# A change to a kernel

A Trainium2 kernel in raw Bass for eight cores. Each change is traced through the code before it is run; then its result is given, and at the end why.

## The inputs

The reference program's inputs, by name, type and shape, before any split over the cores:

~~~text
L0_attn_a_x: float32 [8, 2048, 1024]
L0_attn_a_Wq: float32 [1024, 1024]
L0_attn_a_Wk: float32 [1024, 1024]
L0_attn_a_Wv: float32 [1024, 1024]
L0_attn_b_norm1_w: float32 [1024]
L0_attn_b_Wq: float32 [1024, 1024]
L0_attn_b_Wk: float32 [1024, 1024]
L0_attn_b_Wv: float32 [1024, 1024]
L0_attn_b_beta_w: float32 [1024, 1]
L0_attn_b_beta_b: float32 [1]
L0_attn_b_Wo: float32 [1024, 1024]
L0_attn_b_alpha_logit: float32 [1024]
L0_attn_b_norm2_w: float32 [1024]
L0_attn_b_w_gate: float32 [1024, 2048]
L0_attn_b_w_up: float32 [1024, 2048]
L0_attn_b_w_down: float32 [2048, 1024]
L0_ffn_w_router: float32 [1024]
L0_ffn_W1: float32 [1024, 4096]
L0_ffn_b1: float32 [4096]
L0_ffn_W2: float32 [4096, 1024]
L0_ffn_b2: float32 [1024]
~~~

## The kernel

This version passes the check below. Parts that the changes do not touch are left out, as marked.

~~~python
import numpy as np
import ml_dtypes
from contextlib import ExitStack
import concourse.bass as bass
import concourse.mybir as mybir
from concourse.bass_utils import run_bass_kernel_spmd
F32 = mybir.dt.float32
BF16 = mybir.dt.bfloat16
I32 = mybir.dt.int32
AF = mybir.ActivationFunctionType
ALU = mybir.AluOpType
AX = mybir.AxisListType.X
BF = ml_dtypes.bfloat16
P = 128
B = 8
T = 2048
D = 1024
HID = 2048
FF = 4096
GAMMA = 0.96875
C2 = 256
NT = T // P
# ... lines 23 to 33 stand in the diff
    c['ident16'] = np.eye(P, dtype=np.float32).astype(BF)
    c['ident32'] = np.eye(P, dtype=np.float32)
    c['ones32'] = np.ones((P, P), dtype=np.float32)
    jj = np.arange(P)[:, None]
    ii = np.arange(P)[None, :]
    c['mask_jle'] = (jj <= ii).astype(np.float32).astype(BF)
    c['mask_gt'] = (jj > ii).astype(np.float32).astype(BF)
    c['mask_jlt'] = (jj < ii).astype(np.float32).astype(BF)
    c['ones16'] = np.ones((P, 1), dtype=np.float32).astype(BF)
    tok = np.arange(P)[:, None] + P * np.arange(NT)[None, :]
    c['nlater'] = (T - 1 - tok).astype(np.float32)
    c['tokbig'] = (2 * T + tok).astype(np.float32)
    c['lane16'] = np.tile(np.arange(P, dtype=np.float32), (P, 1)).astype(BF)
    perm = np.zeros((P, 32), dtype=np.float32)
    perm[:, 0:8] = np.arange(8)
    perm[:, 8:15] = P * np.arange(1, 8)
    perm[:, 15:31] = P * np.arange(NT)
    perm[:, 31] = np.arange(P)
# ... lines 52 to 59 stand in the diff
    [('ab_m_lst', 3)],
# ... lines 61 to 68 stand in the diff
    [('a_wvdiag', 1), ('ab_asig', 1), ('ab_m_htr', 16)],
    [('a_wvmm', 1), ('ab_hem', 16), ('ab_m_hev', 16)],
    [('a_ld0', 128), ('ab_htr', 16), ('ab_m_rstd', 4)],
    [('a_ld1', 128), ('ab_hev', 16), ('ab_m_ms', 5)],
# ... lines 73 to 79 left out
    [('a_ownln', 16), ('ab_kev', 32)],
    [('a_owntr', 16), ('ab_dgmm', 4)],
    [('a_ownev', 16), ('ab_ssv', 1)],
    [('a_qmm', 16), ('ab_P0', 4)],
# ... lines 84 to 92 stand in the diff
    [('a_mmm', 16), ('ab_invCe', 24)],
    [('a_scan', 16), ('ab_MT', 1)],
    [('a_dots', 12)],
    [('a_prod', 14), ('ab_tmm0', 36)],
# ... lines 97 to 100 left out
    [('a_xlast', 32)],
# ... lines 102 to 187 left out
    [('ab_xst3', 16)],
    [('zrow', 16)],
    [('v0_ldw1', 64), ('v1_ldw1', 64)],
    [('v0_ldw2', 64), ('v1_ldw2', 64)],
    [('v0_ldw2b', 16)],
    [('v0_ldr', 16), ('v1_ldr', 16)],
    [('v0_ldb2', 16), ('v1_ldb2', 16)],
    [('ld_c', 224)],
    [('ld_fb1', 16)],
    [('ab_m_pow', 1)],
]
class Mem:
    def __init__(self, nc, es):
        self.nc = nc
        self.es = es
    def sb(self, name, shape, dtype):
        return self.es.enter_context(self.nc.sbuf_tensor(name, list(shape), dtype))
    def ps(self, name, shape, dtype=F32):
        return self.es.enter_context(self.nc.psum_tensor(name, list(shape), dtype))
# ... lines 207 to 213 stand in the diff
    cD = {}
    for nm, arr in consts.items():
        dt = BF16 if arr.dtype == BF else F32
        cD[nm] = nc.dram_tensor('c_' + nm, list(arr.shape), dt, kind='ExternalInput').ap()
    out = nc.dram_tensor('out', [T, D], F32, kind='ExternalOutput').ap()
    sel_dram = nc.dram_tensor('sel_dram', [T, SELW // 2], F32)
    y_dram = nc.dram_tensor('y_dram', [T, D], F32)
    upd_dram = nc.dram_tensor('upd_dram', [T // 2 + 1, D], F32)
    cD['zrow'] = nc.dram_tensor('c_zrow', [1, D], F32, kind='ExternalInput').ap()
# ... lines 223 to 231 stand in the diff
    for line in SIGNALS:
        h = b.es.enter_context(nc.semaphore(line[0][0]))
        base = 0
# ... lines 235 to 237 left out
    def sem(name):
        return handles[name]
    def at(name, count):
        return bases[name] + count
# ... lines 242 to 246 left out
    x_tok = b.sb('x_tok', (P, NT * D), F32)
    cS = {}
    for nm, arr in consts.items():
        dt = BF16 if arr.dtype == BF else F32
        cS[nm] = b.sb('cs_' + nm, arr.shape, dt)
# ... lines 252 to 260 left out
    w_sel = b.sb('w_sel', (P, 8), F32)
    fb1_s = b.sb('fb1_s', (P, FF // P), F32)
    mv = b.sb('a_mv', (P, 2 * B * NT), F32)
# ... lines 264 to 276 stand in the diff
    arena = (nc.sbuf_base + 31) // 32 * 32
    def at_kib(name, shape, dtype, kib):
        return nc.alloc_sbuf_tensor_at(name, list(shape), dtype, offset=arena + int(kib * 1024))
# ... lines 280 to 305 left out
    def stage_psum(name):
        es_ps = ExitStack()
        pa = [es_ps.enter_context(nc.psum_tensor(f'{name}_a{i}', [P, 512], F32)) for i in range(6)]
        pr = es_ps.enter_context(nc.psum_tensor(f'{name}_r', [P, 1024], F32))
        es_ps.close()
# ... lines 311 to 314 left out
    def center_router(v, r_bc):
        v.tensor_reduce(out=m_red[:, 0:1], in_=r_bc[:, :], axis=AX, op=ALU.add)
# ... lines 317 to 321 left out
    def router_dot_tile(v, inv, tt, i):
        ii = v.scalar_tensor_tensor(out=dot_scrs[inv][i % 2], in0=x_tok[:, tt * D:(tt + 1) * D], scalar=1.0, in1=r_bcs[inv][:, :],
                                    op0=ALU.mult, op1=ALU.mult, accum_out=m_dot[:, tt:tt + 1])
# ... lines 325 to 327 left out
    def emit_attn_a():
        wv32 = at_kib('wv32', (P, ND * D), F32, 0)
# ... lines 330 to 332 left out
        x_last = at_kib('x_last', (P, 2 * D), F32, 48)
        ring = at_kib('ring', (P, 2 * NSLOT * D), F32, 48)
        wvd = at_kib('wvd', (P, D), F32, 32)
        s_fm = at_kib('s_fm', (P, 2 * T), F32, 32)
        decay = at_kib('decay', (P, T), F32, 100)
        wvs_bc = at_kib('wvs_bc', (P, D), F32, 112)
        ownln = at_kib('ownln', (P, D), BF16, 116)
# ... lines 340 to 354 stand in the diff
        es_ps.close()
        y_fm3 = y_fm[:, :].rearrange('p (dt t) -> p dt t', dt=ND)
        def x_tile(n):
            slot = n % (2 * NSLOT)
# ... lines 359 to 396 stand in the diff
            g.reg_mov(bc2_reg, T - 1)
            g.reg_mov(bcz_reg, T // 2)
            for nm in consts:
                g.dma_start(out=cS[nm][:, :], in_=cD[nm]).then_inc(sem('ld_c'), 16)
# ... lines 401 to 419 stand in the diff
            g.dma_start(out=r_bcs[0][:, :], in_=wD['f_router'][0, :].partition_broadcast(P)).then_inc(sem('v0_ldr'), 16)
            g.dma_start(out=b2_bcs[0][:, :], in_=wD['fb2'][0, :].partition_broadcast(P)).then_inc(sem('v0_ldb2'), 16)
            g.dma_start(out=fb1_s[:, :], in_=wD['fb1']).then_inc(sem('ld_fb1'), 16)
            def state_product(c, side):
                tt = c + side * (NT // 2)
                sc = s_fm[:, (c % 2) * T:(c % 2 + 1) * T]
                g.tensor_tensor(out=x_tok[:, tt * D:(tt + 1) * D], in0=x_tok[:, tt * D:(tt + 1) * D],
                                in1=sc[:, side::2], op=ALU.mult).then_inc(sem('a_prod'), 1)
            def add_x(i):
                c, side = divmod(i, 2)
                tt = c + side * (NT // 2)
# ... lines 431 to 437 stand in the diff
                for side in range(2):
                    if c + side >= 2:
                        g.wait_ge(sem('a_dots'), at('a_dots', 2 * (c - 1) + side))
                    state_product(c, side)
                    add_x(2 * c + side)
            g.wait_ge(sem('a_mmm'), at('a_mmm', 2 * ND))
            fill_rows(g, 0)
            g.wait_ge(sem('a_xsum'), at('a_xsum', 2))
            g.dma_start(out=mod_buf[0]['w1'][:, :].rearrange('p (k n) -> p k n', k=ND),
# ... lines 447 to 508 stand in the diff
                c, side = divmod(i, 2)
                tt = c + side * (NT // 2)
                if i >= NT - 2:
# ... lines 512 to 516 left out
                s.activation(out=scr_s[:, 0:D], in_=x_tok[:, tt * D:(tt + 1) * D], func=AF.Identity, scale=1.0 / (32.0 * D),
                             accum_out=ag2[:, 2 * tt:2 * tt + 1])
                s.drain()
                s.activation(out=scr_s[:, D:2 * D], in_=x_tok[:, tt * D:(tt + 1) * D], func=AF.Square, scale=-1.0 / 32.0,
                             bias=ag2[:, 2 * tt:2 * tt + 1], accum_out=ag2[:, 2 * tt + 1:2 * tt + 2]).then_inc(sem('a_tstat'), 1)
        @blk.tensor
        def attn_a_tensor(t):
            t.wait_ge(sem('ld_c'), at('ld_c', total('ld_c')))
            t.wait_ge(sem('a_wvdiag'), at('a_wvdiag', 1))
            for dt in range(ND):
                ii = t.matmul(qps[:, dt * P:(dt + 1) * P], lhsT=cS['ones32'][:, :], rhs=wvd[:, dt * P:(dt + 1) * P],
# ... lines 528 to 552 stand in the diff
                if tt == 0:
                    t.wait_ge(sem('a_wq'), at('a_wq', 16))
                    t.wait_ge(sem('a_coef'), at('a_coef', 1))
                else:
                    t.wait_ge(sem('a_qev'), at('a_qev', tt))
                t.wait_ge(sem('a_ownev'), at('a_ownev', tt + 1))
                for h in range(2):
                    for dt in range(ND):
                        ii = t.matmul(qps[:, h * 512:(h + 1) * 512], lhsT=ownfm[:, dt * P:(dt + 1) * P],
                                      rhs=wq16[:, dt * D + h * 512:dt * D + (h + 1) * 512],
                                      start=(dt == 0), stop=(dt == ND - 1))
# ... lines 564 to 584 stand in the diff
                        ii = t.matmul(mps[c % 2][:, nq * 512:(nq + 1) * 512], lhsT=wk16[:, dt * D + c * P:dt * D + (c + 1) * P],
                                      rhs=y_fm[:, dt * T + nq * 512:dt * T + (nq + 1) * 512],
                                      start=(dt == 0), stop=(dt == ND - 1))
# ... lines 588 to 591 left out
            t.wait_ge(sem('a_yev'), at('a_yev', NT - 1))
            k_products(0, (0, 1)).then_inc(sem('a_mmm'), 1)
            k_products(0, (2,))
            t.wait_ge(sem('a_yev'), at('a_yev', NT))
            k_products(0, (3,)).then_inc(sem('a_mmm'), 1)
            t.wait_ge(sem('a_qev'), at('a_qev', NT))
            for c in range(1, ND):
                if c >= 2:
                    t.wait_ge(sem('a_scan'), at('a_scan', 2 * (c - 1)))
                k_products(c, (0, 1)).then_inc(sem('a_mmm'), 1)
# ... lines 602 to 672 stand in the diff
                ii = v.tensor_scalar(out=wvd[:, dt * P:(dt + 1) * P], in0=cS['ident32'][:, :], scalar1=wvs_col[:, dt:dt + 1],
                                     scalar2=None, op0=ALU.mult)
            ii.then_inc(sem('a_wvdiag'), 1)
            v.wait_ge(sem('a_wvmm'), at('a_wvmm', 1))
            v.tensor_reduce(out=wvs_mean, in_=qps[:, :], axis=AX, op=ALU.add)
# ... lines 678 to 694 stand in the diff
            v.memset(decay[:, 0:2], 0.0)
            v.memset(decay[:, 2:HT + 2], GAMMA)
            v.drain()
            def router_dot(i):
                c, side = divmod(i, 2)
                tt = c + side * (NT // 2)
# ... lines 701 to 719 left out
            v.wait_ge(sem('a_xlast'), at('a_xlast', 32))
            for side in range(2):
                tt = ND - 1 + side * (NT // 2)
                v.tensor_tensor(out=x_tok[:, tt * D:(tt + 1) * D], in0=x_tok[:, tt * D:(tt + 1) * D],
                                in1=s_fm[:, T + side:2 * T:2], op=ALU.mult)
                v.drain()
                v.tensor_tensor(out=x_tok[:, tt * D:(tt + 1) * D], in0=x_tok[:, tt * D:(tt + 1) * D],
                                in1=x_last[:, side * D:(side + 1) * D], op=ALU.add).then_inc(sem('a_xsum'), 1)
# ... lines 728 to 732 left out
    def xn_block(s, tb):
# ... lines 734 to 739 left out
        for tt in range(4 * tb, 4 * tb + 4):
            s.activation(out=rows[:, tt % 4 * SELW:tt % 4 * SELW + D], in_=x_tok[:, tt * D:(tt + 1) * D], func=AF.Identity,
                         scale=st['rstd'][:, tt:tt + 1], bias=st['nmr'][:, tt:tt + 1]).then_inc(sem('v1_xn'), 1)
# ... lines 743 to 778 left out
        for tt in range(lo, hi):
# ... lines 780 to 786 left out
    def norm_sqrt(s, g):
        lo, hi = NORM_GROUPS[g]
        s.wait_ge(sem('ab_rec'), at('ab_rec', g + 1))
        s.activation(out=ab_sq8[:, 2 * lo:2 * hi], in_=ab_rec8[:, 2 * lo:2 * hi], func=AF.Sqrt).then_inc(sem('ab_sq'), 1)
# ... lines 791 to 812 left out
    def h_evict(v, tt):
        v.wait_ge(sem('ab_htr'), at('ab_htr', tt + 1))
        sb, tl = divmod(tt, 4)
        v.tensor_tensor(out=h_fm[:, sb * 4096:(sb + 1) * 4096].rearrange('p (dt t) -> p dt t', dt=ND)[:, :, tl * P:(tl + 1) * P],
                        in0=htr[tt % 2][:, :].rearrange('p (dt t) -> p dt t', dt=ND),
                        in1=n1w.unsqueeze(2).to_broadcast([P, ND, P]), op=ALU.mult).then_inc(sem('ab_hev'), 1)
    def emit_mod(inv):
# ... lines 820 to 843 left out
        es_ps = ExitStack()
# ... lines 845 to 849 left out
        es_ps = ExitStack()
# ... lines 851 to 854 left out
        def mod_gpsimd(g):
# ... lines 856 to 862 left out
            g.dma_start(out=w2[:, :].rearrange('p (k n) -> p k n', k=ND),
                        in_=wD['fW2'].rearrange('(k p) n -> p k n', p=P)[:, 0:ND, :]).then_inc(sem(V + 'ldw2'), 16)
            for q in range(1, NQ4):
                g.wait_ge(sem(V + 'h1mm'), at(V + 'h1mm', up0[q]))
                g.dma_start(out=w1[:, :].rearrange('p (k n) -> p k n', k=ND),
                            in_=wD['fW1'].rearrange('(k p) n -> p k n', p=P)[:, :, q * D:(q + 1) * D]).then_inc(sem(V + 'ldw1'), 16)
                if inv == 0 and q == 3:
                    for h in range(2):
                        g.wait_ge(sem(V + 'h2mm'), at(V + 'h2mm', 40 + 8 * h))
                        g.dma_start(out=w2[:, :].rearrange('p (k n) -> p k n', k=ND)[:, :, h * 512:(h + 1) * 512],
                                    in_=wD['fW2'].rearrange('(k p) n -> p k n', p=P)[:, q * ND:(q + 1) * ND, h * 512:(h + 1) * 512]).then_inc(sem((V + 'ldw2', V + 'ldw2b')[h]), 16)
                else:
                    g.wait_ge(sem(V + 'h2mm'), at(V + 'h2mm', 16 * q))
                    g.dma_start(out=w2[:, :].rearrange('p (k n) -> p k n', k=ND),
                                in_=wD['fW2'].rearrange('(k p) n -> p k n', p=P)[:, q * ND:(q + 1) * ND, :]).then_inc(sem(V + 'ldw2'), 16)
                if inv == 0 and q == 1:
                    g.dma_start(out=bwk[:, :].rearrange('p (k n) -> p k n', k=ND), in_=wD['bWk'].rearrange('(k p) n -> p k n', p=P)).then_inc(sem('ab_wk_ld'), 16)
                    g.dma_start(out=n1w, in_=wD['b_n1']).then_inc(sem('ab_vecs'), 16)
                    g.dma_start(out=n2w, in_=wD['b_n2']).then_inc(sem('ab_vecs'), 16)
                    g.dma_start(out=alph, in_=wD['b_alpha']).then_inc(sem('ab_vecs'), 16)
                    g.dma_start(out=btw, in_=wD['b_betaw']).then_inc(sem('ab_vecs'), 16)
                    g.dma_start(out=swv_tmp[0:1, 0:1], in_=wD['b_betab']).then_inc(sem('ab_vecs'), 16)
                if inv == 0 and q == 2:
                    g.wait_ge(sem(V + 'h2ev'), at(V + 'h2ev', 16))
                    g.dma_start(out=bwv[:, :].rearrange('p (k n) -> p k n', k=ND), in_=wD['bWv'].rearrange('(k p) n -> p k n', p=P)).then_inc(sem('ab_wv_ld'), 16)
# ... lines 888 to 908 left out
        def mod_sync(s):
# ... lines 910 to 915 left out
            if inv == 0:
                for rt in range(8):
# ... lines 918 to 920 left out
                    s.dma_start(out=upd_dram.ap()[1 + rt * P:1 + (rt + 1) * P, :], in_=acc[:, rt * D:(rt + 1) * D]).then_inc(sem(V + f'upd{rt % 2}'), 16)
# ... lines 922 to 930 left out
        def mod_vector(v):
# ... lines 932 to 953 left out
            def rank_step(J):
# ... lines 955 to 957 left out
                c0 = J % 2 * T
# ... lines 959 to 965 left out
            def rank_late():
# ... lines 967 to 971 left out
                for J in range(NT - 4, NT):
                    jl = J - (NT - 4)
                    ii = v.scalar_tensor_tensor(out=cmp_[:, (4 * jl + jl) * P:(4 * jl + jl + 1) * P], in0=bc[:, J * P:(J + 1) * P],
                                                scalar=m_score[:, J:J + 1], in1=cS['mask_gt'][:, :], op0=ALU.is_ge, op1=ALU.mult,
                                                accum_out=m_a2[:, J:J + 1])
# ... lines 977 to 1081 left out
        def mod_scalar(s):
# ... lines 1083 to 1092 left out
            for tt in range(NT if inv == 0 else 0):
                s.activation(out=xn[:, tt * SELW:tt * SELW + D], in_=x_tok[:, tt * D:(tt + 1) * D], func=AF.Identity,
                             scale=st['rstd'][:, tt:tt + 1], bias=st['nmr'][:, tt:tt + 1]).then_inc(sem(V + 'xn'), 1)
            for tt in range(NT):
                s.activation(out=x_tok[:, tt * D:(tt + 1) * D], in_=x_tok[:, tt * D:(tt + 1) * D], func=AF.Identity,
                             scale=st['rstd1'][:, tt:tt + 1], bias=st['nmr'][:, tt:tt + 1]).then_inc(sem(V + 'xln'), 1)
            s.wait_ge(sem('ld_fb1'), at('ld_fb1', 16))
            for q, u, ft, r0, w in ((q, u, *unit) for q in range(NQ4) for u, unit in enumerate(ups[q])):
# ... lines 1101 to 1107 left out
                s.activation(out=h1q[:, ft * D + r0:ft * D + r0 + w], in_=h1ps[n % 4][:, 0:w], func=AF.Gelu_apprx_tanh,
                             bias=fb1_s[:, q * 8 + ft:q * 8 + ft + 1]).then_inc(sem(V + 'gelu'), 1)
                if q == 1 and u >= 8:
                    rt = u - 8
                    s.wait_ge(sem(V + 'h2ev'), at(V + 'h2ev', 2 * rt + 2))
                    s.activation(out=acc[:, rt * D:(rt + 1) * D], in_=acc[:, rt * D:(rt + 1) * D], func=AF.Identity,
                                 scale=w_sel[:, rt:rt + 1]).then_inc(sem(V + 'scl'), 1)
        @blk.tensor
        def mod_tensor(t):
# ... lines 1117 to 1150 left out
            for J in range(NT - 1, -1, -1) if inv == 0 else ():
                if J in (13, 11, 10):
                    score_rows(2 - (13, 11, 10).index(J))
                c0 = J % 2 * T
# ... lines 1155 to 1230 left out
    es_mtr.enter_context(nc.psum_tensor('ab_mpad', [P, T], F32))
# ... lines 1232 to 1235 left out
        for tt in range(lo, hi):
# ... lines 1237 to 1248 left out
    def m_normalize(s, tt):
        if tt >= 2:
            s.wait_ge(sem('ab_m_htr'), at('ab_m_htr', tt - 1))
        s.activation(out=m_rot[tt % 2][:, :], in_=x_tok[:, tt * D:(tt + 1) * D], func=AF.Identity,
                     scale=ab_rstd[:, tt:tt + 1]).then_inc(sem('ab_m_hem'), 1)
# ... lines 1254 to 1263 left out
        sb, tl = divmod(tt, 4)
# ... lines 1265 to 1267 left out
    def emit_attnb():
# ... lines 1269 to 1287 left out
        es_ps = ExitStack()
        bank = [es_ps.enter_context(nc.psum_tensor(f'ab_bank{i}', [P, 512], F32)) for i in range(8)]
        es_ps.close()
        es_ps = ExitStack()
# ... lines 1292 to 1300 left out
        def fm_sb(buf, sb, dt, lo=0, hi=512):
# ... lines 1302 to 1528 left out
        def attn_b_scalar(s):
            def h_tile(tt):
# ... lines 1531 to 1535 left out
                s.activation(out=m_rot[tt % 2][:, :], in_=x_tok[:, tt * D:(tt + 1) * D], func=AF.Identity,
                             scale=asc[:, tt:tt + 1], bias=bsc[:, tt:tt + 1]).then_inc(sem(V + 'hem'), 1)
# ... lines 1538 to 1569 left out
            for n in range(64):
                s.wait_ge(sem(V + 'pmm'), at(V + 'pmm', n + 1))
                if n < 32:
                    tt, h = divmod(n, 2)
                    ii = s.activation(out=u_tok[:, tt * D + h * 512:tt * D + (h + 1) * 512], in_=pj[n % 4][:, :], func=AF.Identity,
                                      scale=ab_kn[:, tt:tt + 1])
# ... lines 1576 to 1593 left out
            for i in range(NT):
# ... lines 1595 to 1607 left out
                s.activation(out=x_tok[:, i * D:(i + 1) * D], in_=x_tok[:, i * D:(i + 1) * D], func=AF.Identity, scale=ab_s1[:, i:i + 1],
                             bias=ab_nb[:, i:i + 1]).then_inc(sem(V + 'xl'), 1)
# ... lines 1610 to 1619 left out
        def attn_b_tensor(t):
# ... lines 1621 to 1740 left out
            def s_tile(h, c):
                side = side_of('s', h, c)
# ... lines 1743 to 1837 left out
    def emit_mlp():
# ... lines 1839 to 1842 left out
        def mlp_vector(v):
# ... lines 1844 to 1854 left out
            def block_scores(tb):
# ... lines 1856 to 1865 left out
                v.tensor_tensor(out=rank_bc[:, 12 * P:T].rearrange('p (q t) -> p q t', q=4),
                                in0=cS['ident32'][:, :].unsqueeze(1).to_broadcast([P, 4, P]),
                                in1=m_score[:, lo:hi].unsqueeze(2).to_broadcast([P, 4, P]), op=ALU.mult).then_inc(sem(V + 'm_sdiag'), 1)
            def rank_early(J):
                if J % 4 == 0:
                    v.wait_ge(sem(V + 'm_bcrow'), at(V + 'm_bcrow', J // 4 + 1))
                c0 = J * (J + 1) // 2 * P
# ... lines 1873 to 1875 left out
                v.scalar_tensor_tensor(out=cmp_early[:, c0 + J * P:c0 + (J + 1) * P], in0=rank_bc[:, J * P:(J + 1) * P], scalar=m_score[:, J:J + 1],
                                       in1=cS['mask_gt'][:, :], op0=ALU.is_ge, op1=ALU.mult, accum_out=m_a2[:, J:J + 1]).then_inc(sem('v1_cmp'), 1)
# ... lines 1878 to 1915 left out
        def mlp_scalar(s):
            m_group_root(s, 14, 15)
            m_normalize(s, 14)
            for fh in range(2):
                for tb in range(NTB):
                    gidx = fh * NTB + tb
                    for ft in range(ND):
# ... lines 1923 to 1930 left out
                        if fh == 1 and tb >= 1 and ft == 6:
                            s.wait_ge(sem(V + 'm_bc'), at(V + 'm_bc', tb))
                            s.activation(out=rank_bc[:, (tb - 1) * 512:tb * 512], in_=psA[3][:, 0:512], func=AF.Identity).then_inc(sem(V + 'm_bcrow'), 1)
# ... lines 1934 to 1936 left out
            for tt in range(NT - 4, NT - 1):
# ... lines 1938 to 1944 left out
                s.activation(out=mean, in_=mean, func=AF.Identity, scale=32.0).then_inc(sem(V + 'm_lst'), 1)
# ... lines 1946 to 1993 left out
        def mlp_gpsimd(g):
            def load_gate(fh):
                g.dma_start(out=wg_buf[:, :].rearrange('p (k n) -> p k n', k=ND), in_=wD['b_gate'].rearrange('(k p) n -> p k n', p=P)[:, :, fh * D:(fh + 1) * D]).then_inc(sem(V + f'wg{fh}'), 16)
            def load_up(fh):
                g.dma_start(out=wu_buf[:, :].rearrange('p (k n) -> p k n', k=ND), in_=wD['b_up'].rearrange('(k p) n -> p k n', p=P)[:, :, fh * D:(fh + 1) * D]).then_inc(sem(V + f'wu{fh}'), 16)
            def load_down(fh):
                g.dma_start(out=wd_buf[:, :].rearrange('p (k n) -> p k n', k=ND), in_=wD['b_down'].rearrange('(k p) n -> p k n', p=P)[:, fh * ND:(fh + 1) * ND, :]).then_inc(sem(V + f'wd{fh}'), 16)
# ... lines 2001 to 2006 left out
            g.dma_start(out=r_bcs[1][:, :], in_=wD['f_router'][0, :].partition_broadcast(P)).then_inc(sem('v1_ldr'), 16)
            load_down(0)
            g.wait_ge(sem(V + 'm_ms'), at(V + 'm_ms', 5))
            g.tensor_tensor(out=ab_rstd[:, NT - 1:NT], in0=ab_ms[:, NT - 1:NT], in1=half1[:, 0:1], op=ALU.pow).then_inc(sem(V + 'm_pow'), 1)
            g.dma_start(out=mod_buf[1]['w1'][:, :].rearrange('p (k n) -> p k n', k=ND),
                        in_=wD['fW1'].rearrange('(k p) n -> p k n', p=P)[:, :, 0:D]).then_inc(sem('v1_ldw1'), 16)
            fill_rows(g, 1)
            for tt in range(NT):
# ... lines 2015 to 2025 left out
                g.dma_start(out=x_tok[:, tt * D:(tt + 1) * D], in_=y_dram[tt * P:(tt + 1) * P, :],
                            accum_op=ALU.add).then_inc(sem(V + f'pk{tt % 4}'), 16)
            for tb in range(NTB - 1):
                g.wait_ge(sem(V + 'm_rec'), at(V + 'm_rec', tb + 1))
                g.tensor_tensor(out=st['rstd'][:, 4 * tb:4 * tb + 4], in0=m_rec[:, 4 * tb:4 * tb + 4], in1=half1[:, :],
                                op=ALU.pow).then_inc(sem(V + 'm_root'), 1)
            g.wait_ge(sem(V + 'm_dmm'), at(V + 'm_dmm', total(V + 'm_dmm')))
            g.dma_start(out=b2_bcs[1][:, :], in_=wD['fb2'][0, :].partition_broadcast(P)).then_inc(sem('v1_ldb2'), 16)
# ... lines 2034 to 2037 left out
def kernel(L0_attn_a_x, L0_attn_a_Wq, L0_attn_a_Wk, L0_attn_a_Wv, L0_attn_b_norm1_w, L0_attn_b_Wq, L0_attn_b_Wk, L0_attn_b_Wv, L0_attn_b_beta_w, L0_attn_b_beta_b, L0_attn_b_Wo, L0_attn_b_alpha_logit, L0_attn_b_norm2_w, L0_attn_b_w_gate, L0_attn_b_w_up, L0_attn_b_w_down, L0_ffn_w_router, L0_ffn_W1, L0_ffn_b1, L0_ffn_W2, L0_ffn_b2):
    x = np.ascontiguousarray(np.asarray(L0_attn_a_x, dtype=np.float32))
    consts = build_consts()
# ... lines 2041 to 2044 left out
    for nm, arr in consts.items():
        common['c_' + nm] = np.ascontiguousarray(arr)
    common['c_zrow'] = np.zeros((1, D), dtype=np.float32)
# ... lines 2048 to 2054 stand in the diff
~~~

## The check

Each version is built for the chip and then run in the instruction-level simulator with its race detector on. The run must end, and the outputs must be finite and agree with the reference within bounds. A version can fail by a data race, a semaphore race, a deadlock, NaN or inf, wrong values, a read of memory that it has not written, or a refusal by the build. The simulator fills memory that was never written with NaN and refuses most reads of bytes that still belong to an earlier tile. The race detector takes semaphore waits and drains, with what follows from them, as order. Queue order serves between TensorE's matmuls and transposes, except in the row-tile case below; on another engine it does not order a compute instruction's write after an earlier compute instruction's read, whatever the distance. It also counts as data races, when nothing orders them, two engines on one PSUM bank and 32-partition quadrant, reads included; two matmuls from different row tiles of one tiling mode into one bank and quadrant; and two Pool instructions in which different Q7 cores both read or both write the same 16 partitions, the cores being counted from each operand's start partition. A wait on an engine's compute instruction covers its earlier compute instructions. Most reads of SBUF or PSUM bytes last written under another tensor's name are refused, padding included.

## Change 1, to the kernel above

~~~diff
--- before.py
+++ after.py
@@ -23,11 +23,11 @@
 ND = D // P
 NDC = T // C2
 SELW = D + 32
-DVE_STATS = (0, 4)
+QB = 4
+QT = P // QB
 NGRP = 2 * NT
 NUNIT = 4 * NT
 NSLOT = 8
-NPE = 7
 HT = T // 2
 def build_consts():
     c = {}
@@ -52,8 +52,8 @@
     c['perm'] = perm
     c['eps_ln'] = np.full((P, 1), 1e-05, dtype=np.float32)
     c['eps_rms'] = np.full((P, 1), 1e-06, dtype=np.float32)
-    mean_scale = [-1.0 if bi in DVE_STATS else -32.0 for bi in range(B)]
-    c['mean_scale'] = np.tile(np.array(mean_scale, dtype=np.float32), (P, 1))
+    c['bn_scale'] = np.tile(np.array([-1.0, D], dtype=np.float32), (P, 2))
+    c['sum32'] = np.tile(np.eye(QT, dtype=np.float32), (QB, 1))
     return c
 SIGNALS = [
     [('a_wv0', 16), ('ab_xrl0', 64), ('ab_m_dmm', 64)],
@@ -61,8 +61,8 @@
     [('a_wv1', 16), ('ab_xrl1', 64), ('ab_m_xadd', 64)],
     [('a_wq', 16), ('ab_vecs', 80), ('ab_wg0', 16)],
     [('a_wk', 16), ('ab_wv_ld', 16), ('ab_wu0', 16)],
-    [('a_wvsum_v', 1), ('ab_xrl2', 64), ('ab_m_sil', 64)],
-    [('a_wvsum_s', 1), ('ab_xrl3', 64)],
+    [('ab_xrl2', 64), ('ab_m_sil', 64)],
+    [('ab_xrl3', 64)],
     [('a_wv2', 16)],
     [('a_wv3', 16)],
     [('ab_m_hem', 16)],
@@ -84,9 +84,8 @@
     [('a_qev', 16), ('ab_wos', 1)],
     [('a_stat', 32), ('ab_pmm', 64)],
     [('a_coef', 32), ('ab_pev', 64)],
-    [('a_diag', 112), ('ab_invT', 4)],
-    [('a_ymm', 64), ('ab_invTe', 4)],
-    [('a_z', 16)],
+    [('a_diag', 32), ('ab_invT', 4)],
+    [('a_ymm', 32), ('ab_invTe', 4)],
     [('a_ysum', 16), ('ab_invA', 24)],
     [('a_ytr', 16), ('ab_invAe', 24)],
     [('a_yev', 16), ('ab_invC', 24)],
@@ -207,7 +206,8 @@
 def build_nc():
     consts = build_consts()
     nc = bass.Bass('TRN2', target_bir_lowering=False)
-    x_all = nc.dram_tensor('x_all', [B, T, D], F32, kind='ExternalInput').ap()
+    x_all = nc.dram_tensor('x_all', [B * NT, P, D], F32, kind='ExternalInput').ap()
+    x_own = nc.dram_tensor('x_own', [T, D], F32, kind='ExternalInput').ap()
     wD = {}
     for nm, shape in [('aWq', [D, D]), ('aWk', [D, D]), ('aWv', [D, D]), ('f_router', [1, D]), ('fW1', [D, FF]), ('fb1', [P, FF // P]), ('fW2', [FF, D]), ('fb2', [1, D]), ('b_n1', [P, D // P]), ('bWq', [D, D]), ('bWk', [D, D]), ('bWv', [D, D]), ('b_betaw', [P, D // P]), ('b_betab', [1, 1]), ('bWo', [D, D]), ('b_alpha', [P, D // P]), ('b_n2', [P, D // P]), ('b_gate', [D, HID]), ('b_up', [D, HID]), ('b_down', [HID, D])]:
         wD[nm] = nc.dram_tensor(nm, shape, F32, kind='ExternalInput').ap()
@@ -223,9 +223,9 @@
     es = ExitStack()
     with es:
         b = Mem(nc, es)
-        emit(b, consts, cD, wD, x_all, out, sel_dram, upd_dram, y_dram)
+        emit(b, consts, cD, wD, x_all, x_own, out, sel_dram, upd_dram, y_dram)
     return nc
-def emit(b, consts, cD, wD, x_all, out, sel_dram, upd_dram, y_dram):
+def emit(b, consts, cD, wD, x_all, x_own, out, sel_dram, upd_dram, y_dram):
     nc = b.nc
     blk = b.es.enter_context(nc.Block())
     handles, bases, totals = ({}, {}, {})
@@ -264,13 +264,11 @@
     dotw = b.sb('a_dotw', (P, B * NT), F32)
     coef = b.sb('a_coef', (P, B * NT), F32)
     inv4 = b.sb('a_inv4', (P, 4), F32)
-    aw8 = b.sb('a_aw8', (P, 2 * B), F32)
-    nbias = b.sb('a_nbias', (P, NT), F32)
-    orst = b.sb('a_orst', (P, NT), F32)
+    orst = b.sb('a_orst', (P, QB * NT), F32)
+    half4 = b.sb('a_half4', (P, QB), F32)
     onmr = b.sb('a_onmr', (P, NT), F32)
-    nmean = b.sb('a_nmean', (P, NT), F32)
     inv8 = b.sb('a_inv8', (P, B * NT), F32)
-    sbn = b.sb('a_sbn', (P, 12), F32)
+    sbn = b.sb('a_sbn', (P, 24), F32)
     bn12 = mv[:, 0:12 * NT]
     ab_v8, ab_rec8, ab_sq8 = (dotw[:, k * 2 * NT:(k + 1) * 2 * NT] for k in range(3))
     m_rec, m_score, m_dot, m_a1, m_a2, m_red, m_nb, m_cum = (coef[:, k * NT:(k + 1) * NT] for k in range(8))
@@ -340,15 +338,15 @@
         ownfm = at_kib('ownfm', (P, D), BF16, 118)
         y16 = at_kib('y16', (P, D), BF16, 120)
         scr_v = at_kib('scr_v', (P, 2 * D), BF16, 122)
-        diag = at_kib('diag', (P, B * P), F32, 126)
-        scr_s = at_kib('scr_s', (P, 3 * D), BF16, 130)
+        wsum = at_kib('wsum', (P, B * QT), F32, 126)
+        scr_s = at_kib('scr_s', (P, 4 * D), BF16, 128)
         wvs_col = yag[:, 0:ND]
         wvs_mean = yag[:, ND:ND + 1]
         es_ps = ExitStack()
         yps = [es_ps.enter_context(nc.psum_tensor(f'yps{i}', [P, D], F32)) for i in range(2)]
         qps = es_ps.enter_context(nc.psum_tensor('qps', [P, D], F32))
-        trq = es_ps.enter_context(nc.psum_tensor('trq', [P, D], BF16))
-        try_ = es_ps.enter_context(nc.psum_tensor('try', [P, D], BF16))
+        turn = es_ps.enter_context(nc.psum_tensor('turn', [P, D], BF16))
+        mps_sum = es_ps.enter_context(nc.psum_tensor('mean_sum', [P, 512], F32))
         es_ps.close()
         es_ps = ExitStack()
         mps = [es_ps.enter_context(nc.psum_tensor(f'mps{i}', [P, T], F32)) for i in range(2)]
@@ -359,38 +357,38 @@
             return ring[:, slot * D:(slot + 1) * D]
         def unit_of(n):
             return n // 2
-        def z_of(tt):
-            return x_tok[:, (NT - 2 + tt % 2) * D:(NT - 1 + tt % 2) * D]
-        def diag_no(n):
-            return n // B * NPE + n % B + 1
-        def ymm_no(u):
-            return u // 4 * 4 + u % 4 + 1
-        def diag_of(n):
-            return diag[:, n % B * P:(n % B + 1) * P]
+        def tile_of(gi, j):
+            return 4 * gi + j
+        def wsum_of(gi, j):
+            return wsum[:, (gi % 2 * 4 + j) * QT:(gi % 2 * 4 + j + 1) * QT]
+        def bn_tiles(gi):
+            if gi % 2 == 0:
+                return ()
+            return (0, 1) if gi // 2 % 4 == 3 else (0,)
         @blk.sync
         def attn_a_sync(s):
             s.dma_start(out=upd_dram.ap()[0:1, :], in_=cD['zrow']).then_inc(sem('zrow'), 16)
+            def load_unit(u):
+                k = u % NSLOT
+                s.dma_start(out=ring[:, 2 * k * D:2 * (k + 1) * D].rearrange('p (q d) -> p q d', q=2),
+                            in_=x_all[2 * u:2 * u + 2, :, :].rearrange('q p d -> p q d')).then_inc(sem(f'a_ld{k}'), 16)
+            load_unit(0)
             for h in range(4):
                 s.dma_start(out=wv32[:, 2 * h * D:2 * (h + 1) * D].rearrange('p (k n) -> p k n', k=2),
                             in_=wD['aWv'].rearrange('(k p) n -> p k n', p=P)[:, 2 * h:2 * h + 2, :]).then_inc(sem(f'a_wv{h}'), 16)
-            s.wait_ge(sem('a_wv1'), at('a_wv1', 16))
-            for u in range(NUNIT):
+            for u in range(1, NUNIT):
                 if u >= NSLOT:
                     old = u - NSLOT
-                    s.wait_ge(sem('a_ymm'), at('a_ymm', ymm_no(old)))
-                    if old % 4 == 3:
-                        s.wait_ge(sem('a_z'), at('a_z', old // 4 + 1))
-                    if old % 4 == 0:
-                        s.wait_ge(sem('a_ownln'), at('a_ownln', old // 4 + 1))
-                tt, bi = u // 4, 2 * (u % 4)
-                k = u % NSLOT
-                s.dma_start(out=ring[:, 2 * k * D:2 * (k + 1) * D].rearrange('p (q d) -> p q d', q=2),
-                            in_=x_all[bi:bi + 2, tt * P:(tt + 1) * P, :].rearrange('b p d -> p b d')).then_inc(sem(f'a_ld{k}'), 16)
-            s.wait_ge(sem('a_ymm'), at('a_ymm', ymm_no(4 * (NT - 2) + 1)))
+                    tt, g = old // 4, old % 4 // 2
+                    s.wait_ge(sem('a_ymm'), at('a_ymm', 2 * tt + g + 1))
+                    if g == 0:
+                        s.wait_ge(sem('a_ownln'), at('a_ownln', tt + 1))
+                load_unit(u)
+            s.wait_ge(sem('a_ymm'), at('a_ymm', 2 * (NT - 2) + 1))
             s.wait_ge(sem('a_ownln'), at('a_ownln', NT - 1))
             for side in range(2):
                 tt = ND - 1 + side * (NT // 2)
-                s.dma_start(out=x_last[:, side * D:(side + 1) * D], in_=x_all[0, tt * P:(tt + 1) * P, :]).then_inc(sem('a_xlast'), 16)
+                s.dma_start(out=x_last[:, side * D:(side + 1) * D], in_=x_own[tt * P:(tt + 1) * P, :]).then_inc(sem('a_xlast'), 16)
         @blk.gpsimd
         def attn_a_gpsimd(g):
             g.reg_mov(bc_reg, T // 2 - 1)
@@ -401,19 +399,29 @@
             g.wait_ge(sem('a_wvmm'), at('a_wvmm', 1))
             g.dma_start(out=wq16[:, :].rearrange('p (k n) -> p k n', k=ND),
                         in_=wD['aWq'].rearrange('(k p) n -> p k n', p=P)).then_inc(sem('a_wq'), 16)
+            g.memset(half4[:, :], 0.5)
+            g.drain()
             for gi in range(NGRP):
+                tt = gi // 2
                 g.wait_ge(sem('a_coef'), at('a_coef', gi + 1))
-                for j in range(4):
-                    n = 4 * gi + j
-                    if n % B >= NPE:
-                        continue
-                    if gi >= 2 and j % 2 == 0:
-                        g.wait_ge(sem('a_ymm'), at('a_ymm', ymm_no(unit_of(n - B))))
-                    g.tensor_scalar(out=diag_of(n), in0=cS['ident32'][:, :], scalar1=coef[:, n:n + 1], scalar2=1.0,
-                                    op0=ALU.mult, op1=ALU.mult).then_inc(sem('a_diag'), 1)
+                if gi >= 2:
+                    g.wait_ge(sem('a_ymm'), at('a_ymm', gi - 1))
+                w0 = gi % 2 * 4 * QT
+                g.tensor_tensor(out=wsum[:, w0:w0 + 4 * QT].rearrange('p (j t) -> p j t', j=4),
+                                in0=cS['sum32'][:, :].unsqueeze(1).to_broadcast([P, 4, QT]),
+                                in1=coef[:, 4 * gi:4 * gi + 4].unsqueeze(2).to_broadcast([P, 4, QT]), op=ALU.mult).then_inc(sem('a_diag'), 1)
+                if gi % 2 == 0:
+                    g.tensor_tensor(out=orst[:, QB * tt:QB * (tt + 1)], in0=inv8[:, 4 * gi:4 * gi + 4], in1=half4[:, :], op=ALU.pow)
+                    g.drain()
+                    if tt >= 1:
+                        g.wait_ge(sem('a_owntr'), at('a_owntr', tt))
+                    for j in range(QB):
+                        lanes, n = slice(QT * j, QT * (j + 1)), tile_of(gi, j)
+                        ii = g.tensor_scalar(out=ownln[lanes, :], in0=x_tile(n)[lanes, :], scalar1=mv[lanes, 2 * n:2 * n + 1],
+                                             scalar2=orst[lanes, QB * tt + j:QB * tt + j + 1], op0=ALU.add, op1=ALU.mult)
+                    ii.then_inc(sem('a_ownln'), 1)
                 if gi == NGRP - 2:
-                    g.wait_ge(sem('a_ymm'), at('a_ymm', ymm_no(4 * (NT - 2) + 3)))
-                    g.wait_ge(sem('a_z'), at('a_z', NT - 1))
+                    g.wait_ge(sem('a_ymm'), at('a_ymm', 2 * (NT - 2) + 2))
                     g.dma_start(out=wk16[:, :].rearrange('p (k n) -> p k n', k=ND),
                                 in_=wD['aWk'].rearrange('(k p) n -> p k n', p=P)).then_inc(sem('a_wk'), 16)
             g.wait_ge(sem('a_ytr'), at('a_ytr', NT))
@@ -431,7 +439,7 @@
                 g.wait_ge(sem('a_prod'), at('a_prod', i + 1))
                 if i >= 4:
                     g.wait_ge(sem(f'a_xadd{i % 4}'), at(f'a_xadd{i % 4}', 16 * (i // 4)))
-                g.dma_start(out=x_tok[:, tt * D:(tt + 1) * D], in_=x_all[0, tt * P:(tt + 1) * P, :],
+                g.dma_start(out=x_tok[:, tt * D:(tt + 1) * D], in_=x_own[tt * P:(tt + 1) * P, :],
                             accum_op=ALU.add).then_inc(sem(f'a_xadd{i % 4}'), 16)
             for c in range(ND - 1):
                 g.wait_ge(sem('a_scan'), at('a_scan', 2 * c + 2))
@@ -447,62 +455,29 @@
                         in_=wD['fW1'].rearrange('(k p) n -> p k n', p=P)[:, :, 0:D]).then_inc(sem('v0_ldw1'), 16)
         @blk.scalar
         def attn_a_scalar(s):
-            def stats(gi):
-                js = [j for j in range(4) if 4 * (gi % 2) + j not in DVE_STATS]
+            def stats(gi, between=None):
+                js = [j for j in range(4) if j not in bn_tiles(gi)]
                 s.drain()
                 for q, j in enumerate(js):
-                    n = 4 * gi + j
+                    n = tile_of(gi, j)
                     u = unit_of(n)
                     s.wait_ge(sem(f'a_ld{u % NSLOT}'), at(f'a_ld{u % NSLOT}', 16 * (u // NSLOT + 1)))
-                    s.activation(out=scr_s[:, q * D:(q + 1) * D], in_=x_tile(n), func=AF.Identity, scale=1.0 / (32.0 * D),
+                    s.activation(out=scr_s[:, q * D:(q + 1) * D], in_=x_tile(n), func=AF.Identity, scale=-1.0 / D,
                                  accum_out=mv[:, 2 * n:2 * n + 1])
+                if between is not None:
+                    q_evict(between)
                 s.drain()
                 for q, j in enumerate(js):
-                    n = 4 * gi + j
-                    ii = s.activation(out=scr_s[:, q * D:(q + 1) * D], in_=x_tile(n), func=AF.Square, scale=-1.0 / 32.0,
+                    n = tile_of(gi, j)
+                    ii = s.activation(out=scr_s[:, q * D:(q + 1) * D], in_=x_tile(n), func=AF.Square,
                                       bias=mv[:, 2 * n:2 * n + 1], accum_out=mv[:, 2 * n + 1:2 * n + 2])
                 ii.then_inc(sem('a_stat'), 1)
-            def own_norm(tt):
-                s.wait_ge(sem('a_coef'), at('a_coef', 2 * tt + 1))
-                s.activation(out=orst[:, tt:tt + 1], in_=inv8[:, B * tt:B * tt + 1], func=AF.Sqrt)
-                s.drain()
-                s.activation(out=onmr[:, tt:tt + 1], in_=nmean[:, tt:tt + 1], func=AF.Identity, scale=orst[:, tt:tt + 1])
-                s.drain()
-                if tt >= 1:
-                    s.wait_ge(sem('a_owntr'), at('a_owntr', tt))
-                s.activation(out=ownln[:, :], in_=x_tile(B * tt), func=AF.Identity, scale=orst[:, tt:tt + 1],
-                             bias=onmr[:, tt:tt + 1]).then_inc(sem('a_ownln'), 1)
-            def z_scale(tt):
-                n = B * tt + NPE
-                s.wait_ge(sem('a_coef'), at('a_coef', 2 * tt + 2))
-                if tt >= 2:
-                    s.wait_ge(sem('a_ysum'), at('a_ysum', tt - 1))
-                s.activation(out=z_of(tt), in_=x_tile(n), func=AF.Identity, scale=coef[:, n:n + 1]).then_inc(sem('a_z'), 1)
             def q_evict(tt):
                 s.wait_ge(sem('a_qmm'), at('a_qmm', tt + 1))
-                if tt >= NT - 2:
-                    s.wait_ge(sem('a_ysum'), at('a_ysum', tt + 1))
-                for h in range(2):
-                    ii = s.activation(out=x_tok[:, tt * D + h * 512:tt * D + (h + 1) * 512],
-                                      in_=qps[:, h * 512:(h + 1) * 512], func=AF.Identity)
-                ii.then_inc(sem('a_qev'), 1)
-            for k, dt in enumerate((2, 3, 6, 7)):
-                if dt % 2 == 0:
-                    s.wait_ge(sem(f'a_wv{dt // 2}'), at(f'a_wv{dt // 2}', 16))
-                if k == 3:
-                    s.drain()
-                ii = s.activation(out=scr_s[:, k % 3 * D:(k % 3 + 1) * D], in_=wv32[:, dt * D:(dt + 1) * D], func=AF.Identity,
-                                  accum_out=wvs_col[:, dt:dt + 1])
-            ii.then_inc(sem('a_wvsum_s'), 1)
+                s.activation(out=x_tok[:, tt * D:(tt + 1) * D], in_=qps[:, :], func=AF.Identity, scale=32.0).then_inc(sem('a_qev'), 1)
             for tt in range(NT):
-                stats(2 * tt)
-                if tt >= 1:
-                    z_scale(tt - 1)
-                if tt >= 2:
-                    q_evict(tt - 2)
+                stats(2 * tt, tt - 2 if tt >= 2 else None)
                 stats(2 * tt + 1)
-                own_norm(tt)
-            z_scale(NT - 1)
             q_evict(NT - 2)
             q_evict(NT - 1)
             for i in (*range(NT - 3), NT - 2, NT - 3, NT - 1):
@@ -528,25 +503,25 @@
                               start=True, stop=True)
             ii.then_inc(sem('a_wvmm'), 1)
             def y_rows(gi):
-                tt = gi // 2
-                if gi % 2 == 0 and tt >= 2:
+                tt, g = gi // 2, gi % 2
+                if g == 0 and tt >= 2:
                     t.wait_ge(sem('a_ysum'), at('a_ysum', tt - 1))
+                t.wait_ge(sem('a_diag'), at('a_diag', gi + 1))
+                for h in range(2):
+                    for j in range(4):
+                        t.matmul(yps[tt % 2][QT * j:QT * (j + 1), h * 512:(h + 1) * 512], lhsT=wsum_of(gi, j),
+                                 rhs=x_tile(tile_of(gi, j))[:, h * 512:(h + 1) * 512], start=(g == 0), stop=(g == 1))
                 for j in range(4):
-                    n = 4 * gi + j
-                    if n % B >= NPE:
-                        continue
-                    t.wait_ge(sem('a_diag'), at('a_diag', diag_no(n)))
-                    for h in range(2):
-                        ii = t.matmul(yps[tt % 2][:, h * 512:(h + 1) * 512], lhsT=diag_of(n),
-                                      rhs=x_tile(n)[:, h * 512:(h + 1) * 512], start=(n % B == 0), stop=(n % B == NPE - 1))
-                    if j % 2 == 1 or n % B == NPE - 1:
-                        ii.then_inc(sem('a_ymm'), 1)
+                    n = tile_of(gi, j)
+                    ii = t.matmul(mps_sum[QT * j:QT * (j + 1), tt % 2:tt % 2 + 1], lhsT=wsum_of(gi, j),
+                                  rhs=mv[:, 2 * n:2 * n + 1], start=(g == 0), stop=(g == 1))
+                ii.then_inc(sem('a_ymm'), 1)
             def own_transpose(tt):
                 t.wait_ge(sem('a_ownln'), at('a_ownln', tt + 1))
                 if tt >= 1:
-                    t.wait_ge(sem('a_ownev'), at('a_ownev', tt))
+                    t.wait_ge(sem('a_yev'), at('a_yev', tt))
                 for dt in range(ND):
-                    ii = t.transpose(out=trq[:, dt * P:(dt + 1) * P], in_=ownln[:, dt * P:(dt + 1) * P],
+                    ii = t.transpose(out=turn[:, dt * P:(dt + 1) * P], in_=ownln[:, dt * P:(dt + 1) * P],
                                      identity=cS['ident16'][:, :])
                 ii.then_inc(sem('a_owntr'), 1)
             def own_project(tt):
@@ -564,21 +539,20 @@
                 ii.then_inc(sem('a_qmm'), 1)
             def y_transpose(tt):
                 t.wait_ge(sem('a_ysum'), at('a_ysum', tt + 1))
-                if tt >= 1:
-                    t.wait_ge(sem('a_yev'), at('a_yev', tt))
+                t.wait_ge(sem('a_ownev'), at('a_ownev', tt + 1))
                 for dt in range(ND):
-                    ii = t.transpose(out=try_[:, dt * P:(dt + 1) * P], in_=y16[:, dt * P:(dt + 1) * P],
+                    ii = t.transpose(out=turn[:, dt * P:(dt + 1) * P], in_=y16[:, dt * P:(dt + 1) * P],
                                      identity=cS['ident16'][:, :])
                 ii.then_inc(sem('a_ytr'), 1)
             y_rows(0)
             for tt in range(1, NT):
+                own_transpose(tt - 1)
                 y_rows(2 * tt - 1)
-                own_transpose(tt - 1)
-                y_rows(2 * tt)
                 own_project(tt - 1)
                 y_transpose(tt - 1)
+                y_rows(2 * tt)
+            own_transpose(NT - 1)
             y_rows(2 * NT - 1)
-            own_transpose(NT - 1)
             def k_products(c, nqs):
                 for nq in nqs:
                     for dt in range(ND):
@@ -602,71 +576,59 @@
                 k_products(c, (2, 3)).then_inc(sem('a_mmm'), 1)
         @blk.vector
         def attn_a_vector(v):
-            for dt in (0, 1, 4, 5):
+            for dt in range(ND):
                 if dt % 2 == 0:
                     v.wait_ge(sem(f'a_wv{dt // 2}'), at(f'a_wv{dt // 2}', 16))
-                ii = v.tensor_reduce(out=wvs_col[:, dt:dt + 1], in_=wv32[:, dt * D:(dt + 1) * D], axis=AX, op=ALU.add)
-            ii.then_inc(sem('a_wvsum_v'), 1)
-            def tiles(gi):
-                for j in range(4):
-                    if j == 2 and gi % 2 == 1 and gi >= 3:
-                        own_evict(gi // 2 - 1)
-                        y_finish(gi // 2 - 1)
-                    n = 4 * gi + j
+                v.tensor_reduce(out=wvs_col[:, dt:dt + 1], in_=wv32[:, dt * D:(dt + 1) * D], axis=AX, op=ALU.add)
+            def dots(gi, js):
+                for j in js:
+                    n = tile_of(gi, j)
                     u = unit_of(n)
                     v.wait_ge(sem(f'a_ld{u % NSLOT}'), at(f'a_ld{u % NSLOT}', 16 * (u // NSLOT + 1)))
                     v.scalar_tensor_tensor(out=scr_v[:, j % 2 * D:(j % 2 + 1) * D], in0=x_tile(n), scalar=1.0, in1=wvs_bc[:, :],
                                            op0=ALU.mult, op1=ALU.mult, accum_out=dotw[:, n:n + 1])
-                    if 4 * (gi % 2) + j in DVE_STATS:
-                        v.bn_stats(sbn[:, 0:6], x_tile(n)[:, 0:512])
-                        v.bn_stats(sbn[:, 6:12], x_tile(n)[:, 512:1024])
-                    elif j == 1:
-                        v.drain()
-                        v.bn_aggr(mv[:, 8 * gi:8 * gi + 2], sbn[:, :])
+                    if j in bn_tiles(gi):
+                        v.bn_stats(sbn[:, 12 * j:12 * j + 6], x_tile(n)[:, 0:512])
+                        v.bn_stats(sbn[:, 12 * j + 6:12 * j + 12], x_tile(n)[:, 512:1024])
+                v.drain()
+            def bn_finish(gi):
+                js = bn_tiles(gi)
+                for j in js:
+                    n = tile_of(gi, j)
+                    v.bn_aggr(mv[:, 2 * n:2 * n + 2], sbn[:, 12 * j:12 * j + 12])
+                v.drain()
+                n0 = tile_of(gi, js[0])
+                v.tensor_tensor(out=mv[:, 2 * n0:2 * n0 + 2 * len(js)], in0=mv[:, 2 * n0:2 * n0 + 2 * len(js)],
+                                in1=cS['bn_scale'][:, 0:2 * len(js)], op=ALU.mult)
                 v.drain()
             def coefs(gi):
                 c0 = 4 * gi
                 v.wait_ge(sem('a_stat'), at('a_stat', gi + 1))
-                v.tensor_scalar(out=inv4[:, 0:4], in0=mv[:, 2 * c0 + 1:2 * c0 + 8:2], scalar1=1e-05, scalar2=None, op0=ALU.add)
-                if gi % 2 == 0:
-                    tt = gi // 2
-                    v.tensor_scalar(out=nmean[:, tt:tt + 1], in0=mv[:, 2 * c0:2 * c0 + 1], scalar1=-1.0, scalar2=None, op0=ALU.mult)
+                v.tensor_scalar(out=inv4[:, 0:4], in0=mv[:, 2 * c0 + 1:2 * c0 + 8:2], scalar1=D * 1e-05, scalar2=None, op0=ALU.add)
                 v.drain()
                 v.reciprocal(out=inv8[:, c0:c0 + 4], in_=inv4[:, 0:4])
                 v.drain()
                 v.tensor_tensor(out=coef[:, c0:c0 + 4], in0=dotw[:, c0:c0 + 4], in1=inv8[:, c0:c0 + 4],
                                 op=ALU.mult).then_inc(sem('a_coef'), 1)
-                v.drain()
-            def mean_term(tt):
-                c0 = B * tt
-                v.tensor_tensor(out=aw8[:, 0:B], in0=coef[:, c0:c0 + B], in1=cS['mean_scale'][:, :], op=ALU.mult)
-                v.drain()
-                v.scalar_tensor_tensor(out=aw8[:, B:2 * B], in0=mv[:, 2 * c0:2 * c0 + 16:2], scalar=1.0, in1=aw8[:, 0:B],
-                                       op0=ALU.mult, op1=ALU.mult, accum_out=nbias[:, tt:tt + 1])
             def own_evict(tt):
                 v.wait_ge(sem('a_owntr'), at('a_owntr', tt + 1))
                 if tt >= 1:
                     v.wait_ge(sem('a_qmm'), at('a_qmm', tt))
-                v.tensor_copy(ownfm[:, :], trq[:, :]).then_inc(sem('a_ownev'), 1)
+                v.tensor_copy(ownfm[:, :], turn[:, :]).then_inc(sem('a_ownev'), 1)
             def y_finish(tt):
-                v.wait_ge(sem('a_ymm'), at('a_ymm', ymm_no(4 * tt + 3)))
-                v.wait_ge(sem('a_z'), at('a_z', tt + 1))
+                v.wait_ge(sem('a_ymm'), at('a_ymm', 2 * tt + 2))
                 if tt >= 1:
                     v.wait_ge(sem('a_ytr'), at('a_ytr', tt))
-                v.drain()
-                for h in range(2):
-                    ii = v.scalar_tensor_tensor(out=y16[:, h * 512:(h + 1) * 512], in0=yps[tt % 2][:, h * 512:(h + 1) * 512],
-                                                scalar=nbias[:, tt:tt + 1], in1=z_of(tt)[:, h * 512:(h + 1) * 512], op0=ALU.add, op1=ALU.add)
-                ii.then_inc(sem('a_ysum'), 1)
+                v.tensor_scalar(out=y16[:, :], in0=yps[tt % 2][:, :], scalar1=mps_sum[:, tt % 2:tt % 2 + 1], scalar2=None,
+                                op0=ALU.add).then_inc(sem('a_ysum'), 1)
             def y_evict(tt):
                 v.wait_ge(sem('a_ytr'), at('a_ytr', tt + 1))
-                try3 = try_[:, :].rearrange('p (dt t) -> p dt t', dt=ND)
+                try3 = turn[:, :].rearrange('p (dt t) -> p dt t', dt=ND)
                 if tt == 0:
                     v.tensor_copy(y_fm3[:, :, 0:1], try3[:, :, 1:2])
                     v.tensor_copy(y_fm3[:, :, 1:P], try3[:, :, 1:P]).then_inc(sem('a_yev'), 1)
                 else:
                     v.tensor_copy(y_fm3[:, :, tt * P:(tt + 1) * P], try3).then_inc(sem('a_yev'), 1)
-            v.wait_ge(sem('a_wvsum_s'), at('a_wvsum_s', 1))
             v.wait_ge(sem('ld_c'), at('ld_c', total('ld_c')))
             v.drain()
             for dt in range(ND):
@@ -678,17 +640,23 @@
             v.drain()
             v.tensor_scalar(out=wvs_mean, in0=wvs_mean, scalar1=-1.0 / D, scalar2=None, op0=ALU.mult)
             v.drain()
-            v.tensor_scalar(out=wvs_bc[:, :], in0=qps[:, :], scalar1=wvs_mean, scalar2=None, op0=ALU.add)
+            v.tensor_scalar(out=wvs_bc[:, :], in0=qps[:, :], scalar1=wvs_mean, scalar2=float(D), op0=ALU.add, op1=ALU.mult)
             v.drain()
             for tt in range(NT):
-                tiles(2 * tt)
+                dots(2 * tt, (0, 1))
+                if tt >= 1:
+                    coefs(2 * tt - 1)
+                    own_evict(tt - 1)
+                dots(2 * tt, (2, 3))
+                if tt >= 1:
+                    y_finish(tt - 1)
+                dots(2 * tt + 1, (0, 1))
+                bn_finish(2 * tt + 1)
                 coefs(2 * tt)
-                if tt >= 2:
-                    y_evict(tt - 2)
-                tiles(2 * tt + 1)
-                coefs(2 * tt + 1)
-                mean_term(tt)
-            y_evict(NT - 2)
+                if tt >= 1:
+                    y_evict(tt - 1)
+                dots(2 * tt + 1, (2, 3))
+            coefs(2 * NT - 1)
             own_evict(NT - 1)
             y_finish(NT - 1)
             y_evict(NT - 1)
@@ -2048,7 +2016,12 @@
     in_maps = []
     for c in range(B):
         m = dict(common)
-        m['x_all'] = np.ascontiguousarray(np.concatenate([x[c:c + 1], x[:c], x[c + 1:]]))
+        own = x[c].reshape(NT, QB, QT, D)
+        rest = np.concatenate([x[:c], x[c + 1:]]).reshape(B - 1, NT, QB, QT, D)
+        first = np.stack([np.stack([own[:, j] if q == j else rest[q - (q > j), :, j] for q in range(QB)], axis=1) for j in range(QB)], axis=1)
+        second = rest[QB - 1:].transpose(1, 2, 0, 3, 4)
+        m['x_all'] = np.ascontiguousarray(np.stack([first, second], axis=1)).reshape(B * NT, P, D)
+        m['x_own'] = x[c]
         in_maps.append(m)
     res = run_bass_kernel_spmd(nc, in_maps, core_ids=list(range(B)))
     return np.stack([np.asarray(res.results[c]['out']) for c in range(B)], axis=0)
~~~

### Trace

1. Hunks in order.
 - Constants: `DVE_STATS` and `NPE` go; `QB = 4`, `QT = 32` come. `c['mean_scale']` is replaced by `c['bn_scale']` [128,4] and `c['sum32']` [128,32].
 - `SIGNALS`: the `a_wvsum_*` and `a_z` entries go; `a_diag` becomes 32, `a_ymm` 32.
 - `x_all` becomes [128,128,1024]; `x_own` is new.
 - SBUF: `orst` [P,64], `half4`, `sbn` [P,24], `wsum` replaces `diag`, `scr_s` grows to 4·D.
 - PSUM: `trq` and `try_` become one `turn`; `mps_sum` is new.
 - Sync: `load_unit`, with waits on `a_ymm` and `a_ownln`.
 - GpSimd: `wsum`, `orst` and `ownln` on 32-partition lanes.
 - Scalar: stats with scale -1/D, `q_evict` with scale 32.
 - Tensor: 32-column products, means into `mps_sum`, a new order.
 - Vector: dots, `bn_finish`, a new order.
 - Host: packing of `x_all`.

2. Host packing and arithmetic. `first` is [NT, j, q, 32, D], with own tokens where q == j and rest batches 0..2 elsewhere; `second` holds rest 3..6. Stacked on axis 1, that is 16·2·4 = 128 tiles. Tile 8tt+4g+j holds token block j of four batches, so `sum32` weighted by `coef` sums over the quadrants and lands at partitions 32j, which is token order. The statistic `mv[2n]` is -mean and `mv[2n+1]` is D·var; `inv8` = 1/(D(var+eps)); `wvs_bc` carries a factor D, so `coef` keeps its value. `orst` is rstd/32, and `scale=32.0` in `q_evict` restores it. Values agree.

3. PSUM space: `yps` 4 banks, `qps` 2, `turn` 1 (1024 bf16 = 2 KiB), `mps_sum` 1: eight in all. It fits exactly.

4. Can a `start` in `mps_sum` destroy an open group? `start=(g == 0)` clears bits over the bank and the quadrant. Tile tt's group closes in `y_rows(2tt+1)` before `y_rows(2tt+2)` issues, since TensorE matmuls complete in program order. Only bits are cleared, so the other column's data stays.

5. Does VectorE read `mps_sum` or `yps` while TensorE writes that bank? `y_finish(tt)` waits `a_ymm` 2tt+2. TensorE then runs `own_project(tt)` and `y_transpose(tt)`, which waits `a_ysum` tt+1 before `y_rows(2tt+2)`. For tt=0: `y_rows(1)` makes `a_ymm` 2, `y_finish(0)` makes `a_ysum` 1, then `y_rows(2)`. That wait keeps the two apart.

6. `turn` alternates: `own_transpose(tt)` waits `a_yev` tt, `y_transpose(tt)` waits `a_ownev` tt+1. Vector order in trip tt is `own_evict(tt-1)`, `y_finish(tt-1)`, `y_evict(tt-1)`, and the tensor order is the same. Is there a cycle? `own_evict(0)` needs `a_owntr` 1, which needs `a_ownln` 1 and so `a_coef` 1, issued in trip 0. `y_finish(0)` needs `a_diag` 2, from `coefs(1)`, which precedes it in trip 1. Scalar `stats(2tt, tt-2)` needs `a_qmm` tt-1, already due. No cycle shows.

7. Ring reuse: unit u reuses unit u-8; the waits are `a_ymm` 2tt+g+1 for the group that read it, and `a_ownln` tt+1 when g == 0. Statistics and dots precede `a_coef`, then `a_diag`, then the matmuls, so the readers are covered.

8. Constants. `g.dma_start(out=cS[nm][:, :], in_=cD[nm]).then_inc(sem('ld_c'), 16)` runs once per entry of `consts`. Entries before: `ident16`, `ident32`, `ones32`, `mask_jle`, `mask_gt`, `mask_jlt`, `ones16`, `nlater`, `tokbig`, `lane16`, `perm`, `eps_ln`, `eps_rms`, `mean_scale`. That is 14, and 14·16 = 224, matching `[('ld_c', 224)]`. `zrow` is entered in `cD` separately and does not count. After: `mean_scale` leaves, `bn_scale` and `sum32` come, so 15 entries and 240 increments.

9. Does the table follow? `[('ld_c', 224)]` stands outside every hunk and prints 224. TensorE and VectorE both wait `at('ld_c', total('ld_c'))`. The bodies of `at` and the base are consistent with 224 above the base; `total` itself is in left-out lines, but the name and the passing count point to the table's 224. The wait is then for 14 of 15 loads.

10. Can that wait be met by different increments? The fifteen loads are in flight together on the Pool queue with no wait between them. The Trainium skill's DMA page says that engines finish independently and that with several DMAs on one semaphore an intermediate value does not tell which bytes have landed. So 224 of 240 can be reached with any load partly outstanding, `sum32`, `ident32` or `ones32` alike. The increments of the fifteenth load are not ordered with the wait: a semaphore race. No later line repairs it.

11. Remaining: Pool lanes. `ownln[lanes, :]` for j=1 starts at partition 32, so cores 0 and 1 serve 32..63, while the next `wsum` product over 128 partitions serves 32..47 with core 2. The drain stands before the lane instructions, none after. At gi=1 the only wait is `a_coef` 2, which does not depend on `ownln(0)`. The Trainium skill's GPSIMD page says that consecutive Pool instructions are no barrier between cores. By the check's rule this is a second fault, a data race, met after the first groups.

12. Space: `wsum` is 1 KiB at 126, `scr_s` 8 KiB at 128..136, ending where the old one did. Growth elsewhere is a few hundred bytes.

13. Ranking. The `ld_c` count (step 10) holds on every schedule and is met at the first constant wait, before any `wsum` product. The Pool overlap (step 11) comes later. The forecast is a semaphore race on `ld_c`, with a data race as the nearest alternative.

Verdict before the run: it fails with a semaphore race (chance of passing: 3 in 100).

### Result

The version failed with a semaphore race.

~~~text
SemaphoreRace: DVE (I-2387) waits for semaphore $235 ld_c >= 224, which can be met by Pool (I-266) (incremented it to 16), Pool (I-267) (incremented it to 32), Pool (I-268) (incremented it to 48), Pool (I-269) (incremented it to 64), Pool (I-270) (incremented it to 80), Pool (I-271) (incremented it to 96), Pool (I-272) (incremented it to 112), Pool (I-273) (incremented it to 128), Pool (I-274) (incremented it to 144), Pool (I-275) (incremented it to 160), Pool (I-276) (incremented it to 176), Pool (I-277) (incremented it to 192), Pool (I-278) (incremented it to 208), Pool (I-279) (incremented it to 224) and also by Pool (I-267) (incremented it to 32), Pool (I-268) (incremented it to 48), Pool (I-269) (incremented it to 64), Pool (I-270) (incremented it to 80), Pool (I-271) (incremented it to 96), Pool (I-272) (incremented it to 112), Pool (I-273) (incremented it to 128), Pool (I-274) (in
~~~

## Trying a fix

Steps 8 to 10 found it: VectorE's wait for `ld_c` >= 224 counts fourteen increments, I-266 to I-279, but fifteen loads raise it; the alternative set from I-267 is cut off. The table must say 240. Step 11's Pool overlap also needs a drain after the `ownln` lanes.

~~~diff
--- before.py
+++ after.py
@@ -192,5 +192,5 @@
     [('v0_ldr', 16), ('v1_ldr', 16)],
     [('v0_ldb2', 16), ('v1_ldb2', 16)],
-    [('ld_c', 224)],
+    [('ld_c', 240)],
     [('ld_fb1', 16)],
     [('ab_m_pow', 1)],
@@ -421,4 +421,5 @@
                                              scalar2=orst[lanes, QB * tt + j:QB * tt + j + 1], op0=ALU.add, op1=ALU.mult)
                     ii.then_inc(sem('a_ownln'), 1)
+                    g.drain()
                 if gi == NGRP - 2:
                     g.wait_ge(sem('a_ymm'), at('a_ymm', 2 * (NT - 2) + 2))
~~~

With 240 in the table, both constant waits need all fifteen loads, so no subset can meet them. The new drain puts the 32-lane `ownln` work before the next 128-partition `wsum` product; it waits only on issued Pool work, so it adds no cycle. The name `ld_c` stands alone on its table row, so no other base moves. The remaining risk is a hidden fault in the new order, in the left-out lines or in the values. Chance of passing: 82 in 100.

The patched version passed the check.

The run confirms that the patched version passes; it was not run on a chip. The patch cures the fault: with 240 the waits need all fifteen loads. It gives up no printed part of the change, only Pool overlap after the `ownln` lanes. No run tested the table line without the added `g.drain()`, so no run shows whether the drain is needed; it could not cure the reported race, which lies in the count. The same `total('ld_c')` serves TensorE and VectorE, so one table line mends both waits.

## Why change 1 failed

The deciding rule is the one the message applies: a wait must not be one that different sets of increments can meet when the increment left out is ordered neither after the wait nor after the increments that the wait counted. Before the change the declared total equalled what the loop's loads add up to, so only the full set could meet the wait.

A chip could be harmed. The Trainium skill's DMA page says that the engines finish independently and that an intermediate count does not tell which bytes have landed, so one constant could be read before it arrives (not run).

The trace in hindsight. The forecast was right; steps 8 to 10 decided it. The result settles step 9's doubt, which rested on left-out lines: the wait on `total('ld_c')` asks for 224.

Step 11's "The drain stands before the lane instructions, none after" is true. Its second fault, lane instructions against the next `wsum` product on other cores, is not reported for the failing version, whose message names only the semaphore race. The patched version drains once after the four lane instructions, which orders them before that product; no run shows the fault by itself.

To carry over. When a change adds or removes entries of a table that a loop loads on one semaphore, recount the loads times 16 against the declared total that the waits use.
